# A change to a kernel

A Trainium2 kernel in raw Bass. Each change is traced through the code before it is run; then its result is given, and at the end why.

## The inputs

From the reference program:

~~~python
kernel_name = 'mk_gnn_resnorm_d4_gnn_r16_6c43f1'
~~~

The reference program's inputs, by name, type and shape:

~~~text
x: float32 [6250, 64]
src: int32 [200000]
dst: int32 [200000]
edge_attr_16: float32 [200000, 16]
edge_attr_8: float32 [200000, 8]
edge_weight: float32 [200000]
edge_weight1: float32 [200000, 1]
L0_gnn_w1: float32 [2, 64, 64]
L0_gnn_root1: float32 [64, 64]
L0_gnn_b1: float32 [64]
L0_gnn_w2: float32 [2, 64, 64]
L0_gnn_root2: float32 [64, 64]
L0_gnn_b2: float32 [64]
L1_gnn_weight: float32 [256, 64]
L1_gnn_bias: float32 [64]
L1_gnn_trans_weight: float32 [8, 64]
L1_gnn_attention_weight: float32 [64, 1]
L1_gnn_edge_attention_weight: float32 [64, 1]
L1_gnn_agg_weights: float32 [3]
L2_gnn_w1: float32 [64, 16]
L2_gnn_b1: float32 [16]
L2_gnn_w2: float32 [16, 32]
L2_gnn_b2: float32 [32]
L2_gnn_w3: float32 [32, 64]
L2_gnn_b3: float32 [64]
L2_gnn_lw: float32 [128, 64]
L2_gnn_lb: float32 [64]
L3_gnn_Wn: float32 [64, 64]
L3_gnn_We: float32 [16, 64]
L3_gnn_att_src: float32 [64]
L3_gnn_att_dst: float32 [64]
L3_gnn_att_edge: float32 [64]
~~~

## The kernel

This version passes the check below. Parts that the changes do not touch are left out, as marked.

~~~python
from contextlib import ExitStack
import numpy as np
import concourse.bass as bass
from concourse import mybir
from concourse.alu_op_type import AluOpType as ALU
F32 = mybir.dt.float32
BF16 = mybir.dt.bfloat16
I32 = mybir.dt.int32
ACT = mybir.ActivationFunctionType
AX = mybir.AxisListType
P = 128
N = 6250
C = 64
E = 200000
J = -(-N // P)
NP = P * J
B = 16
T = -(-E // (P * 2 * B)) * 2 * B
EP = P * T
IT = T // (2 * B)
LAST = (N - 1) // J
REST = N - LAST * J
LABELS, EDIM = 8, 16
BIG = 1.0e30
ROUND = 12582912.0
GROUP = 4
PAIR = (0, 4, 8, 7)
PAIRS = GROUP * (GROUP + 1) // 2
RANKED = B // 2
SENT = 1 + C + LABELS
RUN = C + LABELS + 2 * C
SLICE = 16
GROUP_SLOTS = 7
PICKS = {16: 5, 32: 6}
CLASSES = 4
CLASS = -(-J // CLASSES)
class Chain:
    def __init__(self, eng, sem, base=0):
        self.eng, self.sem, self.n = eng, sem, base
# ... lines 40 to 45 left out
        self.sem, self.base = sem, 0
def flat(ap):
    return ap.rearrange("p a b -> p (a b)")
def offsets(ap):
    return bass.IndirectOffsetOnAxis(ap=ap, axis=0)
def dense(nc, sig, xs, weights, out, width, store=None, bias=None, block=None, scope=None, prepare=None, ready=0):
    G = GROUP_SLOTS
    GROUPS = J // G
    with ExitStack() as ctx:
        ctx = scope or ctx
        uid = nc.next_id()
        K = len(xs)
        k_dims = [w.shape[0] for w in weights]
        def sb(name, shape):
            return [ctx.enter_context(nc.sbuf_tensor(f"{name}{uid}_{b}", shape, F32)) for b in range(2)]
        xin = [sb(f"xin{k}_", [P, G, d]) for k, d in enumerate(k_dims)]
        xt = [sb(f"xt{k}_", [d, G, P]) for k, d in enumerate(k_dims)]
        tp = [ctx.enter_context(nc.psum_tensor(f"tp{uid}_{k}", [P, 8, P], F32)) for k in range(K)]
        slot = next(s for s in (64, 128, 256) if width <= s)
        ACCS = 2 if 2 * K + slot // 32 <= 8 and block is None else 1
        acc = [ctx.enter_context(nc.psum_tensor(f"acc{uid}_{b}", [P, 8, slot], F32)) for b in range(ACCS)]
        block = block or ctx.enter_context(nc.Block())
        dve_s = sig["dve_step"]
        dve_base, prepared = dve_s.base, [0]
        copied, turned, turned_sb, product, saved, moved = (sig[n] for n in ("copied", "turned", "turned_sb", "product", "saved", "moved"))
# ... lines 71 to 152 left out
                        ins = nc.tensor.transpose(tp[k][0:k_dims[k], g, :], xin[k][b][:, g, :], sig["ident"][:])
# ... lines 154 to 169 left out
            def _(sp):
                def send(i, b):
                    sp.wait_ge(saved.sem, saved.base + i + 1)
                    sp.dma_start(store[:, bass.ds(i * G, G), :], out[:, bass.ds(i * G, G), 0:store.shape[2]]).then_inc(moved.sem, 16)
                each_group(sp, send)
                sp.wait_ge(moved.sem, moved.base + 16 * GROUPS)
# ... lines 176 to 178 left out
def complete_and_fetch(nc, sig, carries, final, n_sum, width, fix_at, running, ends, agg, beside=None, groups=()):
    link, step_pen, use_pen = carries
# ... lines 181 to 184 left out
        ps = ctx.enter_context(nc.psum_tensor(f"pcarry{uid}", [P, 512], F32))
# ... lines 186 to 188 left out
        block = ctx.enter_context(nc.Block())
        fetched, pe_s, dve_s = sig["fetched"], sig["pe_step"], sig["dve_step"]
# ... lines 191 to 205 left out
        def _(pe):
            nc.tensor.matmul(ps[:, 0:n_sum], link[:], final[:, 0:n_sum], start=True, stop=True).then_inc(pe_s.sem, 1)
            if n_max:
                nc.tensor.transpose(pt[0:n_max, 0:P], final[:, n_sum:width], sig["ident"][:]).then_inc(pe_s.sem, 1)
                pe.wait_ge(dve_s.sem, dve_s.base + 4)
                nc.tensor.transpose(pt[:, P:P + n_max], run[0:n_max, 0:P], sig["ident"][0:n_max, 0:n_max]).then_inc(pe_s.sem, 1)
# ... lines 212 to 233 left out
def spread(ap, n):
    return ap.unsqueeze(2).broadcast_to([ap.shape[0], ap.shape[1], n])
def repeat(ap, n):
    return ap.unsqueeze(1).broadcast_to([ap.shape[0], n, ap.shape[1]])
def carry_masks(nc, sig, first, last, link, step_pen, use_pen, block=None, scope=None, ready=None):
    with ExitStack() as ctx:
        uid = nc.next_id()
        ctx = scope or ctx
        diag = ctx.enter_context(nc.sbuf_tensor(f"diag{uid}", [P, P], F32))
        near = ctx.enter_context(nc.sbuf_tensor(f"near{uid}", [P, 2 * P], F32))
        ps = ctx.enter_context(nc.psum_tensor(f"pmask{uid}", [P, 512], F32))
        block = block or ctx.enter_context(nc.Block())
        pe_s, dve_s = sig["pe_step"], sig["dve_step"]
        @block.tensor
        def _(pe):
            pe.wait_ge(dve_s.sem, dve_s.base + 1)
            nc.tensor.matmul(ps[:, 0:P], sig["ones"][:], diag[:], start=True, stop=True).then_inc(pe_s.sem, 1)
            pe.wait_ge(dve_s.sem, dve_s.base + 4)
            nc.tensor.matmul(ps[:, P:3 * P], sig["ones"][:], near[:], start=True, stop=True).then_inc(pe_s.sem, 1)
# ... lines 253 to 257 left out
            step(nc.vector.tensor_scalar(diag[:], sig["ident"][:], first, None, ALU.mult))
# ... lines 259 to 267 left out
def node_ranges(nc, sig, cnt, begin, end_row, begin_row, block=None, scope=None):
    with ExitStack() as ctx:
        uid = nc.next_id()
        ctx = scope or ctx
        upto = ctx.enter_context(nc.sbuf_tensor(f"upto{uid}", [P, J], F32))
        has = ctx.enter_context(nc.sbuf_tensor(f"has{uid}", [P, J], F32))
        tmp = ctx.enter_context(nc.sbuf_tensor(f"rtmp{uid}", [P, J], F32))
        ps = ctx.enter_context(nc.psum_tensor(f"pbefore{uid}", [P, 512], F32))
        block = block or ctx.enter_context(nc.Block())
        pe_s, dve_s = sig["pe_step"], sig["dve_step"]
        @block.tensor
        def _(pe):
            pe.wait_ge(dve_s.sem, dve_s.base + 1)
            nc.tensor.matmul(ps[:, 0:1], sig["upper"][:], upto[:, J - 1:J], start=True, stop=True).then_inc(pe_s.sem, 1)
# ... lines 282 to 295 left out
def layer_norm(nc, sig, y, out, block=None, scope=None, prepare=None):
    with ExitStack() as ctx:
        uid = nc.next_id()
        ctx = scope or ctx
# ... lines 300 to 302 left out
        block = block or ctx.enter_context(nc.Block())
        act_s, dve_s = sig["act_step"], sig["dve_step"]
# ... lines 305 to 324 left out
        def _(act):
            for cut, made in zip(cuts, variances):
                act.wait_ge(dve_s.sem, made)
                nc.scalar.activation(std[:, cut], s[:, cut], ACT.Sqrt).then_inc(act_s.sem, 1)
        act_s.base += len(cuts)
def spline_pass(nc, sig, table, width, edge, running, final, zeros, cleared=()):
    count, ranked, extra = "count" in edge, edge.get("ranked"), "extra" in edge
    rank = ranked is not None
    per = 2 + B + 2 * count + 4 * rank
    with ExitStack() as ctx:
        uid = nc.next_id()
        def sb(name, shape, dt=F32):
            return ctx.enter_context(nc.sbuf_tensor(f"{name}{uid}", shape, dt))
        def pair(name, shape, dt=F32):
            return [sb(f"{name}{h}_", shape, dt) for h in range(2)]
        def sem(name):
            return ctx.enter_context(nc.semaphore(f"{name}{uid}"))
        index = pair("index", [P, B], I32)
        weight = pair("weight", [P, B])
        keep = pair("keep", [P, B])
        rows = pair("rows", [P, B, 2 * C])
        msg = pair("msg", [P, B, width])
# ... lines 347 to 350 left out
        stepped = sem("stepped")
# ... lines 352 to 357 left out
        if rank:
# ... lines 359 to 364 left out
            p_seen = ctx.enter_context(nc.psum_tensor(f"p_seen{uid}", [P, 512], F32))
            p_turn = ctx.enter_context(nc.psum_tensor(f"p_turn{uid}", [P, 8, P], BF16))
            p_same = ctx.enter_context(nc.psum_tensor(f"p_same{uid}", [P, 12, P], F32))
            p_look = ctx.enter_context(nc.psum_tensor(f"p_look{uid}", [P, RANKED, C], F32))
            turned, turned_sb, same, same_sb, summed, seen_sb, looked = (sem(n) for n in ("turned", "turned_sb", "same", "same_sb", "summed", "seen_sb", "looked"))
        block = ctx.enter_context(nc.Block())
        running_v = running[0:EP, :].rearrange("(p t) c -> p t c", p=P)
        INIT = per
# ... lines 373 to 386 left out
        def _(pool):
            with pool.Fori(0, IT) as i:
                for h in range(2):
                    pool.wait_ge(indexed[h], i + 1)
                    pool.sem_inc(sig["rounds"].sem, 1)
                    for k in range(B):
                        pool.indirect_dma_start(out=rows[h][:, k, :], out_offset=None, in_=table,
                                                in_offset=offsets(index[h][:, k:k + 1])).then_inc(gathered[h], 16)
# ... lines 395 to 470 left out
                        nc.tensor.matmul(p_seen[:, 0:J], sig["ident"][:], seen[q % 2][:], start=True, stop=False)
# ... lines 472 to 512 left out
                    def step(ins):
                        ins.then_inc(stepped, 1)
                        n[0] += 1
                    def after():
                        dve.wait_ge(stepped, INIT + per * (2 * i + h) + n[0])
# ... lines 518 to 544 left out
        block = ctx.enter_context(nc.Block())
# ... lines 546 to 560 left out
def graph_pass(nc, sig, table, width, edge, parts, running, final, zeros):
# ... lines 562 to 566 left out
    per = 2 + 2 * N_PICKS + 1 + CHAIN
    INIT = 2 * per
# ... lines 569 to 571 left out
    with ExitStack() as ctx:
        uid = nc.next_id()
        def sb(name, shape, dt=F32):
            return ctx.enter_context(nc.sbuf_tensor(f"{name}{uid}", shape, dt))
        def pair(name, shape, dt=F32):
            return [sb(f"{name}{h}_", shape, dt) for h in range(2)]
        def sem(name):
            return ctx.enter_context(nc.semaphore(f"{name}{uid}"))
        index = pair("index", [P, GATHERED], I32)
        weight, keep = pair("weight", [P, B]), pair("keep", [P, B])
# ... lines 582 to 584 left out
        rows, msg = (pair(n, [P, B, width]) for n in ("rows", "msg"))
        run = pair("run", [P, 1 + B, width])
        both, two, held = sb("both", [P, B // 2]), sb("two", [P, B // 2, width]), sb("held", [P, B // 2, width])
        picked = [sb(f"picked{k}_", [P, SLICE, CLASS]) for k in range(3)]
        p_turn = ctx.enter_context(nc.psum_tensor(f"p_turn{uid}", [P, 2, 8, P], BF16))
        p_slots = ctx.enter_context(nc.psum_tensor(f"p_slots{uid}", [P, N_PICKS, 512], F32))
        gathered, stored, indexed, staged = ([sem(f"{n}{h}_") for h in range(2)] for n in ("gathered", "stored", "indexed", "staged"))
        stepped, turned, turned_sb, looked = (sem(n) for n in ("stepped", "turned", "turned_sb", "looked"))
        block = ctx.enter_context(nc.Block())
        running_v = running[0:EP, :].rearrange("(p t) c -> p t c", p=P)
        @block.sync
        def _(sp):
            for h in range(2):
                cut = slice(h * width // 2, (h + 1) * width // 2)
# ... lines 599 to 606 left out
        def _(pool):
            with pool.Fori(0, IT) as i:
                for h in range(2):
                    pool.wait_ge(indexed[h], i + 1)
                    pool.sem_inc(sig["rounds"].sem, 1)
                    for k in range(GATHERED):
                        pool.indirect_dma_start(out=rows[h][:, ON_CHIP + k, :], out_offset=None, in_=table,
                                                in_offset=offsets(index[h][:, k:k + 1])).then_inc(gathered[h], 16)
# ... lines 615 to 639 left out
        def _(pe):
            def turn(n, h, k):
# ... lines 642 to 646 left out
                for q in range(CLASSES):
                    ins = nc.tensor.transpose(p_turn[:, k % 2, q, :], one_lo[h][:, k, q * P:(q + 1) * P], sig["ident_b"][:])
                ins.then_inc(turned, 1)
            def multiply(n, h, k):
                pe.wait_ge(turned_sb, ON_CHIP * n + k + 1)
                for c in range(SLICES):
                    m = k * SLICES + c
                    pe.wait_ge(stepped, INIT + per * (n - 1) + picked_at(0, m))
                    for q in range(CLASSES):
                        for part_no, part in enumerate(parts):
                            ins = nc.tensor.matmul(p_slots[:, m, 0:CLASS * SLICE], lo_t[h][:, k, q, :], flat(part[:, c, q * CLASS:(q + 1) * CLASS, :]),
# ... lines 658 to 679 left out
                    def step(ins):
                        ins.then_inc(stepped, 1)
                        n[0] += 1
                    def after(back=0):
                        dve.wait_ge(stepped, INIT + per * (2 * i + h) + n[0] - back)
# ... lines 685 to 718 left out
def spread_to_edges(nc, sig, block, node_rows, begin_row, edge_rows, table, first_key, first_rows, saved=0):
# ... lines 720 to 722 left out
        def _(pool):
            for j in range(J):
                if saved and j % 7 == 0:
                    pool.wait_ge(sig["saved"].sem, saved + j // 7 + 1)
                pool.indirect_dma_start(out=edge_rows, out_offset=offsets(begin_row[:, j:j + 1]), in_=node_rows[:, j, :], in_offset=None,
                                        bounds_check=EP - 1, oob_is_err=False).then_inc(fetched.sem, 16)
            pool.wait_ge(moved.sem, moved.base)
            pool.indirect_dma_start(out=first_rows[:], out_offset=None, in_=table, in_offset=offsets(first_key)).then_inc(fetched.sem, 16)
            pool.wait_ge(fetched.sem, fetched.base + 16 * (J + 1))
        fetched.base += 16 * (J + 1)
def attention_pass(nc, sig, table, edge, labels, label_rows, node_rows, first_rows, w_label, w_label_att, running, final, sent, zeros):
    KEY, OUT0, LABEL0, IN0, EF0, WIDE = 0, 1, 1 + C, SENT, SENT + C, SENT + 2 * C
    SUMS = LABELS + C
    per = 1 + B + 11 + 2 * B
    with ExitStack() as ctx:
        def sb(name, shape, dt=F32):
            return ctx.enter_context(nc.sbuf_tensor(name, shape, dt))
        def pair(name, shape, dt=F32):
            return [sb(f"{name}{h}", shape, dt) for h in range(2)]
        def sem(name):
            return ctx.enter_context(nc.semaphore(name))
        index, place = pair("a_index", [P, B], I32), pair("a_place", [P, B], I32)
        keep, pen, rank, key = pair("a_keep", [P, B]), pair("a_pen", [P, B]), pair("a_rank", [P, B]), pair("a_key", [P, B])
        rows = pair("a_rows", [P, B, 2 * C + 1])
# ... lines 747 to 749 left out
        score = pair("a_score", [P, B])
        label_score, att = pair("a_label_score", [P, B]), pair("a_att", [P, B])
        msg = pair("a_msg", [P, B, WIDE])
        run = pair("a_run", [P, B, RUN])
        p_label = [ctx.enter_context(nc.psum_tensor(f"a_p_label{h}", [P, B, C], F32)) for h in range(2)]
        p_score = [ctx.enter_context(nc.psum_tensor(f"a_p_score{h}", [P, 512], F32)) for h in range(2)]
        gathered, stored, staged, indexed, loaded, scattered = ([sem(f"a_{n}{h}") for h in range(2)] for n in ("gathered", "stored", "staged", "indexed", "loaded", "scattered"))
        stepped, labelled, activated = sem("a_stepped"), sem("a_labelled"), sem("a_activated")
        block = ctx.enter_context(nc.Block())
        running_v = running[0:EP, :].rearrange("(p t) c -> p t c", p=P)
        node_rows_v = node_rows[0:EP, :].rearrange("(p t) c -> p t c", p=P)
        INIT = 2 * per
        PLACED = 1 + B + 11
        @block.sync
        def _(sp):
# ... lines 765 to 771 left out
            for h in range(2):
                cut = slice(h * RUN // 2, (h + 1) * RUN // 2)
# ... lines 774 to 833 left out
        def _(pe):
            with pe.Fori(0, IT) as i:
                for h in range(2):
                    pe.wait_ge(loaded[h], 48 * (i + 1))
                    pe.wait_ge(stepped, INIT + per * (2 * i + h - 1))
                    for k in range(B):
                        edges = label[h][:, k * P:(k + 1) * P]
                        nc.tensor.matmul(p_label[h][:, k, :], edges, w_label, start=True, stop=True)
                        ins = nc.tensor.matmul(p_score[h][:, k:k + 1], edges, w_label_att, start=True, stop=True)
                    ins.then_inc(labelled, 1)
        @block.vector
        def _(dve):
# ... lines 846 to 851 left out
                    def step(ins):
                        ins.then_inc(stepped, 1)
                        n[0] += 1
                    def after(back=0):
                        dve.wait_ge(stepped, INIT + per * (2 * i + h) + n[0] - back)
# ... lines 857 to 900 left out
            nc.vector.tensor_copy(final[:], run[1][:, B - 1, :]).then_inc(stepped, 1)
def source_pass(nc, sig, block, ctx, sent, w_labels, running, final, zeros):
    SUMS = C + LABELS
    PRODUCTS = B * C // 512
    per = 4 + 2 * B
    KEPT = 4
    def sb(name, shape, dt=F32):
        return ctx.enter_context(nc.sbuf_tensor(name, shape, dt))
    def pair(name, shape, dt=F32):
        return [sb(f"{name}{h}", shape, dt) for h in range(2)]
    def sem(name):
        return ctx.enter_context(nc.semaphore(name))
    rows = pair("s_rows", [P, B, SENT])
    msg = pair("s_msg", [P, B, LABELS + 2 * C])
    run = pair("s_run", [P, B, RUN])
    keep, pen = pair("s_keep", [P, B]), pair("s_pen", [P, B])
    label, label_t = sb("s_label", [P, B, LABELS]), sb("s_label_t", [B * LABELS, P])
    last_key = sb("s_last_key", [P, 1])
    p_turn = ctx.enter_context(nc.psum_tensor("s_p_turn", [P, 512], F32))
    p_ef = ctx.enter_context(nc.psum_tensor("s_p_ef", [P, B, C], F32))
    loaded, stored = ([sem(f"s_{n}{h}") for h in range(2)] for n in ("loaded", "stored"))
    stepped, copied, taken, turned, turned_sb, projected, peaked = (
        sem(f"s_{n}") for n in ("stepped", "copied", "taken", "turned", "turned_sb", "projected", "peaked"))
    running_v = running[0:EP, :].rearrange("(p t) c -> p t c", p=P)
    sent_v = sent.rearrange("(p t) c -> p t c", p=P)
    INIT = 2 * per
    @block.sync
    def _(sp):
        for h in range(2):
            cut = slice(h * RUN // 2, (h + 1) * RUN // 2)
            sp.dma_start(running[EP:EP + 1, cut], zeros[0:1, cut]).then_inc(stored[h], 16)
        with sp.Fori(0, IT) as i:
            for h in range(2):
                sp.wait_ge(stepped, INIT + per * (2 * i + h + 1))
                sp.dma_start(running_v[:, bass.ds((2 * i + h) * B, B), :], run[h][:]).then_inc(stored[h], 16)
        for h in range(2):
            sp.wait_ge(stored[h], 16 * (IT + 1))
    @block.scalar
    def _(act):
        def load(h, n):
            act.dma_start(rows[h][:], sent_v[:, bass.ds(n * B, B), :]).then_inc(loaded[h], 16)
        def messages(h, i):
            n = 2 * i + h
            act.wait_ge(loaded[h], 16 * (i + 1))
            act.wait_ge(turned, n + 1)
            nc.scalar.activation(label[:], rows[h][:, :, 1 + C:SENT], ACT.Copy).then_inc(taken, 1)
            act.wait_ge(turned, n + 2)
            nc.scalar.activation(label_t[:], p_turn[:, 0:P], ACT.Copy).then_inc(turned_sb, 1)
            act.wait_ge(stepped, INIT + per * (n - 1))
            nc.scalar.activation(msg[h][:, :, 0:LABELS], rows[h][:, :, 1 + C:SENT], ACT.Copy).then_inc(copied, 1)
            nc.scalar.activation(msg[h][:, :, LABELS:SUMS], rows[h][:, :, 1:1 + C], ACT.Copy).then_inc(copied, 1)
            for m in range(PRODUCTS):
                act.wait_ge(projected, PRODUCTS * n + m + 1)
                cut = slice(m * B // PRODUCTS, (m + 1) * B // PRODUCTS)
                nc.scalar.activation(msg[h][:, cut, SUMS:SUMS + C], p_ef[:, cut, :], ACT.Copy).then_inc(peaked, 1)
        act.sem_inc(turned, 1)
# ... lines 957 to 967 left out
    def _(pe):
        pe.sem_inc(peaked, PRODUCTS)
        with pe.Fori(0, IT) as i:
            for h in range(2):
# ... lines 972 to 975 left out
                nc.tensor.transpose(p_turn[:, 0:P], flat(label[:]), sig["ident"][:]).then_inc(turned, 1)
                pe.wait_ge(turned_sb, n + 1)
                for m in range(PRODUCTS):
                    cut = slice(m * B // PRODUCTS, (m + 1) * B // PRODUCTS)
                    nc.tensor.matmul(flat(p_ef[:, cut, :]), label_t[:], flat(w_labels[:, cut, :]), start=True, stop=True).then_inc(projected, 1)
    @block.vector
    def _(dve):
# ... lines 983 to 985 left out
        with dve.Fori(0, IT) as i:
            for h in range(2):
                n = [0]
                def step(ins):
                    ins.then_inc(stepped, 1)
                    n[0] += 1
                def after(back=0):
                    dve.wait_ge(stepped, INIT + per * (2 * i + h) + n[0] - back)
                dve.wait_ge(loaded[h], 16 * (i + 1))
# ... lines 995 to 1003 left out
                for k in range(B):
# ... lines 1005 to 1007 left out
                    step(nc.vector.scalar_tensor_tensor(run[h][:, k, 0:SUMS], before[:, 0:SUMS], keep[h][:, k:k + 1], msg[h][:, k, 0:SUMS], ALU.mult, ALU.add))
                    if k:
                        after(1)
                    step(nc.vector.scalar_tensor_tensor(run[h][:, k, SUMS:RUN], before[:, SUMS:RUN], pen[h][:, k:k + 1], msg[h][:, k, LABELS:LABELS + 2 * C], ALU.add, ALU.max))
# ... lines 1012 to 1020 stand in the diff
        def pair(name, shape, dt=F32):
            return [sb(f"{name}{h}", shape, dt) for h in range(2)]
        def sem(name):
# ... lines 1024 to 1049 stand in the diff
            sp.dma_start(running[EP:EP + 1, :], zeros[0:1, 0:W]).then_inc(stored[0], 16)
            load(0, 0)
            load(1, 1)
            with sp.Fori(0, IT - 1) as i:
# ... lines 1054 to 1061 left out
        def _(pool):
            with pool.Fori(0, IT) as i:
                for h in range(2):
                    pool.wait_ge(indexed[h], i + 1)
                    pool.wait_ge(stepped, INIT + per * (2 * i + h - 2) + MADE)
                    pool.sem_inc(sig["rounds"].sem, 1)
                    for k in range(B):
                        pool.indirect_dma_start(out=rows[h][:, k, :], out_offset=None, in_=table,
                                                in_offset=offsets(index[h][:, k:k + 1])).then_inc(gathered[h], 16)
        @block.scalar
        def _(act):
            def stage_index(h, at):
                nc.scalar.copy(index[h][:], edge["src"][:, bass.ds(at, B)]).then_inc(indexed[h], 1)
            def stage(h, at):
                nc.scalar.activation(keep[h][:], edge["keep"][:, bass.ds(at, B)], ACT.Copy)
                nc.scalar.activation(at_dst[h][:], edge["at_dst"][:, bass.ds(at, B)], ACT.Copy).then_inc(staged[h], 1)
            stage_index(0, 0)
            stage_index(1, B)
            stage(0, 0)
# ... lines 1081 to 1105 stand in the diff
            nc.vector.memset(top[1][:, B:B + 1], -BIG).then_inc(stepped, INIT - 1)
            with dve.Fori(0, IT) as i:
                for h in range(2):
                    n = [0]
                    def step(ins):
                        ins.then_inc(stepped, 1)
                        n[0] += 1
                    def after(back=0):
                        dve.wait_ge(stepped, INIT + per * (2 * i + h) + n[0] - back)
                    dve.wait_ge(staged[h], i + 1)
# ... lines 1116 to 1126 stand in the diff
                    step(nc.vector.tensor_scalar(bounded[h][:], score[h][:], -1.0e9, None, ALU.max))
                    after()
                    step(nc.vector.tensor_tensor_scan(top[h][:, 1:1 + B], pen[h][:], bounded[h][:], top[h][:, 0:1], ALU.add, ALU.max))
                    after()
                    step(nc.vector.tensor_tensor(exps[h][:, 0:B], score[h][:], top[h][:, 1:1 + B], ALU.subtract))
# ... lines 1132 to 1142 stand in the diff
                        before = run[h][:, k - 1, 0:S] if k else run[1 - h][:, B - 1, 0:S]
                        after()
                        step(nc.vector.scalar_tensor_tensor(run[h][:, k, 0:S], before, factor[h][:, B + k:B + k + 1], msg[h][:, k, :], ALU.mult, ALU.add))
                    step(nc.vector.tensor_copy(run[h][:, :, S], top[h][:, 1:1 + B]))
                    assert n[0] == per, n
# ... lines 1148 to 1154 stand in the diff
        fixed, diag, tops, weight_t, weight = sb("m_fixed", [P, W]), sb("m_diag", [P, P]), sb("m_tops", [P, P]), sb("m_weight_t", [P, P]), sb("m_weight", [P, P])
        top, neg, scale = sb("m_top", [P, 1]), sb("m_neg", [P, 1]), sb("m_scale", [P, 1])
        ps = ctx.enter_context(nc.psum_tensor("m_ps", [P, 512], F32))
        pt = ctx.enter_context(nc.psum_tensor("m_pt", [P, 512], F32))
        block = ctx.enter_context(nc.Block())
        fetched, pe_s, act_s, dve_s = sig["fetched"], sig["pe_step"], sig["act_step"], sig["dve_step"]
        @block.gpsimd
        def _(pool):
            pool.indirect_dma_start(out=fixed[:], out_offset=None, in_=running, in_offset=offsets(fix_at[:])).then_inc(fetched.sem, 16)
            pool.wait_ge(dve_s.sem, dve_s.base + 8)
            pool.indirect_dma_start(out=running, out_offset=offsets(fix_at[:]), in_=fixed[:], in_offset=None).then_inc(fetched.sem, 16)
            pool.wait_ge(fetched.sem, fetched.base + 32)
            for j in range(J):
                pool.indirect_dma_start(out=agg[:, j, :], out_offset=None, in_=running, in_offset=offsets(ends[:, j:j + 1])).then_inc(groups[j // GROUP_SLOTS].sem, 16)
# ... lines 1169 to 1171 left out
        def _(pe):
            nc.tensor.transpose(pt[:, 0:P], link[:], sig["ident"][:]).then_inc(pe_s.sem, 1)
            pe.wait_ge(dve_s.sem, dve_s.base + 1)
            nc.tensor.matmul(ps[:, 0:P], sig["ones"][:], diag[:], start=True, stop=True).then_inc(pe_s.sem, 1)
            pe.wait_ge(act_s.sem, act_s.base + 1)
            nc.tensor.transpose(pt[:, P:2 * P], weight_t[:], sig["ident"][:]).then_inc(pe_s.sem, 1)
            pe.wait_ge(dve_s.sem, dve_s.base + 7)
            nc.tensor.matmul(ps[:, P:P + S], weight[:], final[:, 0:S], start=True, stop=True).then_inc(pe_s.sem, 1)
        @block.scalar
        def _(act):
            act.wait_ge(dve_s.sem, dve_s.base + 6)
            nc.scalar.activation(weight_t[:], tops[:], ACT.Exp, bias=neg[:]).then_inc(act_s.sem, 1)
            nc.scalar.activation(scale[:], fixed[:, S:W], ACT.Exp, bias=neg[:]).then_inc(act_s.sem, 1)
        @block.vector
        def _(dve):
            step = Chain(dve, dve_s.sem, dve_s.base)
            step(nc.vector.tensor_scalar(diag[:], sig["ident"][:], final[:, S:W], None, ALU.mult))
            dve.wait_ge(pe_s.sem, pe_s.base + 2)
# ... lines 1190 to 1195 left out
            dve.wait_ge(pe_s.sem, pe_s.base + 3)
            step(nc.vector.tensor_copy(weight[:], pt[:, P:2 * P]))
            dve.wait_ge(pe_s.sem, pe_s.base + 4)
# ... lines 1199 to 1207 left out
def on_vector(nc, sig, body, block=None):
    with ExitStack() as ctx:
        block = block or ctx.enter_context(nc.Block())
        @block.vector
        def _(dve):
            step = Chain(dve, sig["dve_step"].sem, sig["dve_step"].base)
            body(step)
            sig["dve_step"].base = step.n
def on_groups(nc, sig, prepare, block):
    @block.vector
    def _(dve):
        step = Chain(dve, sig["dve_step"].sem, sig["dve_step"].base)
        for g in range(J // GROUP_SLOTS):
            prepare(dve, step, g, slice(g * GROUP_SLOTS, (g + 1) * GROUP_SLOTS))
        sig["dve_step"].base = step.n
def moves(nc, sig, copies, block=None, after=0):
    with ExitStack() as ctx:
        block = block or ctx.enter_context(nc.Block())
        moved = sig["moved"]
        @block.sync
        def _(sp):
            if after:
                sp.wait_ge(sig["dve_step"].sem, after)
            for to, of in copies:
# ... lines 1232 to 1238 stand in the diff
    with ExitStack() as ctx:
        def dram(name, shape):
            return nc.dram_tensor(name, shape, F32, kind="Internal").ap()
        def sb(name, shape, dt=F32, scope=ctx):
            return scope.enter_context(nc.sbuf_tensor(name, shape, dt))
        sig = {n: Signal(ctx.enter_context(nc.semaphore(n))) for n in
               ("copied", "turned", "turned_sb", "product", "saved", "fetched", "pe_step", "act_step", "dve_step", "pool_step", "moved", "rounds")}
        groups = [Signal(ctx.enter_context(nc.semaphore(f"fetched_group{g}"))) for g in range(J // GROUP_SLOTS)]
        spline_table = dram("spline_table", [NP, 2 * C])
        att_table = dram("att_table", [NP, 2 * C + 1])
# ... lines 1249 to 1255 stand in the diff
            return table.rearrange("(p j) c -> p j c", p=P)
        def steps(rows):
            return rows.rearrange("(p t) c -> p t c", p=P)
        with nc.Block() as block:
            @block.sync
            def _(sp):
                for name in ("copied", "turned", "turned_sb", "product", "saved"):
                    sp.sem_inc(sig[name].sem, 2)
                    sig[name].base = 2
# ... lines 1265 to 1269 left out
        zeros = sb("zeros", [P, max(B, J - REST) * C])
        src_i = sb("src_i", [P, T + 2 * B], I32)
        keep = sb("keep", [P, T + B])
# ... lines 1273 to 1275 left out
        first_dst, first_dst_f, last_dst_f, fix_dst = sb("first_dst", [P, 1], I32), sb("first_dst_f", [P, 1]), sb("last_dst_f", [P, 1]), sb("fix_dst", [P, 1], I32)
        link, step_pen, use_pen = sb("link", [P, P]), sb("step_pen", [P, P]), sb("use_pen", [P, P])
        xs = sb("xs", [P, J, C])
        y = sb("y", [P, J, C])
        final = sb("final", [P, 4 * C])
        cnt_dst, cnt_src, begin_dst, begin_src = (sb(n, [P, J]) for n in ("cnt_dst", "cnt_src", "begin_dst", "begin_src"))
        end_dst, first_at, end_src = (sb(n, [P, J], I32) for n in ("end_dst", "first_at", "end_src"))
        r_dst, r_src, ew_sum, dinv = (sb(n, [P, J]) for n in ("r_dst", "r_src", "ew_sum", "dinv"))
# ... lines 1284 to 1288 left out
        w1, w2, w3 = sb("gw1s", [C, 16]), sb("gw2s", [16, 32]), sb("gw3s", [32, C])
        gb = [sb(f"gb{k}", [P, c]) for k, c in enumerate((16, 32, C))]
# ... lines 1291 to 1297 stand in the diff
            (twt[:, 2 * LABELS:3 * LABELS], trans_t), (ea[:], edge_att), (att_b[:], att.broadcast_to([P, C])), (mix[:], agg_weights.broadcast_to([P, 3])),
            *((w_labels[k * LABELS:(k + 1) * LABELS, k, :], trans) for k in range(B)),
            (w1[:], gw1), (w2[:], gw2), (w3[:], gw3), (gb[0][:], gb1.broadcast_to([P, 16])), (gb[1][:], gb2.broadcast_to([P, 32])),
            (gb[2][:], gb3.broadcast_to([P, C])), (lws[0][:], lw[0:C, :]), (lws[1][:], lw[C:2 * C, :]), (lbs[:], lb.broadcast_to([P, C])),
# ... lines 1302 to 1385 left out
        with ExitStack() as tmp:
# ... lines 1387 to 1389 left out
            for k in range(2):
                node_rows, to = (xs, h) if k == 0 else (h, y)
                width = C + 1 if k == 0 else C
                edge = {"src": src_i, "keep": keep, "weight": u_s, "src_lo": src_lo, "src_hi": src_hi, "rank": rank, "seen": cnt_src, "ranked": k * RANKED}
# ... lines 1394 to 1397 left out
                with ExitStack() as fetch:
# ... lines 1399 to 1401 left out
                    def mean_and_own(dve, step, g, cut):
                        dve.wait_ge(groups[g].sem, groups[g].base)
# ... lines 1404 to 1429 left out
        with ExitStack() as tmp:
# ... lines 1431 to 1433 left out
            with ExitStack() as rows:
                t1 = sb("t1", [P, J, 2 * C + 1], F32, rows)
                with ExitStack() as c2:
                    ps = c2.enter_context(nc.psum_tensor("p_label_att", [P, 512], F32))
                    block = c2.enter_context(nc.Block())
                    act_s, pe_s, dve_s = sig["act_step"], sig["pe_step"], sig["dve_step"]
                    TABLE, SHIFTED, DEGREES = dve_s.base + 4, dve_s.base + 6, dve_s.base + 9
                    @block.scalar
                    def _(act):
                        act.wait_ge(dve_s.sem, SHIFTED)
                        nc.scalar.activation(mix[:], mix[:], ACT.Exp).then_inc(act_s.sem, 1)
                        act.wait_ge(dve_s.sem, DEGREES)
                        nc.scalar.activation(dinv[:], ew_sum[:], ACT.Sqrt).then_inc(act_s.sem, 1)
                    @block.tensor
                    def _(pe):
                        nc.tensor.matmul(ps[0:LABELS, 0:1], twt[:, 0:LABELS], ea[:], start=True, stop=True).then_inc(pe_s.sem, 1)
                        nc.tensor.matmul(ps[0:2 * LABELS, C:2 * C], twt[:, 0:2 * LABELS], w_ef[:, 0, :], start=True, stop=False)
                        nc.tensor.matmul(ps[0:2 * LABELS, C:2 * C], twt[:, LABELS:3 * LABELS], w_ef[:, 1, :], start=False, stop=True).then_inc(pe_s.sem, 1)
# ... lines 1452 to 1475 left out
                        step(V.tensor_tensor(lws[0][:], lws[0][:], sig["ident"][0:C, 0:C], ALU.add))
# ... lines 1477 to 1511 left out
                def _(pool):
                    pool.wait_ge(dve_s.sem, dve_s.base + 1)
                    pool.indirect_dma_start(out=end_first[:], out_offset=None, in_=range_table, in_offset=offsets(first_src[:])).then_inc(fetched.sem, 16)
                @block.vector
                def _(dve):
                    step = Chain(dve, dve_s.sem, dve_s.base)
                    step(V.tensor_copy(first_src[:], ends[:, 0:1]))
                    step(V.tensor_scalar(chunk_end[:], chunk_row[:], float(T), None, ALU.add))
                    dve.wait_ge(fetched.sem, fetched.base + 16)
                    step(V.tensor_tensor(fix_src[:], end_first[:], chunk_end[:], ALU.min))
                    dve_s.base = step.n
# ... lines 1523 to 1545 left out
        with ExitStack() as tmp:
            widths = (16, 16, 32)
            t = [sb(f"gt{k}", [P, J, c], F32, tmp) for k, c in enumerate(widths)]
            agg = [sb(f"gagg{k}", [P, J, c], F32, tmp) for k, c in enumerate(widths)]
            x2, x3, x4 = sb("x2", [P, J, 16], F32, tmp), sb("x3", [P, J, 32], F32, tmp), sb("x4", [P, J, C], F32, tmp)
            def convolve(k, make, beside):
                c = widths[k]
                with ExitStack() as split:
                    parts = [sb(f"part{k}_{n}", [P, c // SLICE, CLASSES * CLASS, SLICE], BF16, split) for n in range(3)]
                    store_and_split(nc, sig, make, t[k], c, nodes(gcn_table[k]), parts)
                    edge = {"src": src_i, "src_key": src_key, "src_slot": src_hi, "keep": keep, "weight": ew_s}
                    graph_pass(nc, sig, gcn_table[k], c, edge, parts, running[c], final, zeros)
                def own_part(dve, step, g, cut):
                    dve.wait_ge(groups[g].sem, groups[g].base)
# ... lines 1560 to 1586 left out
        with ExitStack() as tmp:
            t3 = sb("t3", [P, J, C + 2], F32, tmp)
            first_rows = sb("first_rows3", [P, C + 2], F32, tmp)
# ... lines 1590 to 1607 stand in the diff
                block = scope.enter_context(nc.Block())
                saved = sig["saved"].base
                dense(nc, sig, [xs], [wns[:]], t3, C + 2, nodes(soft_table), block=block, scope=scope)
                spread_to_edges(nc, sig, block, t3[:, :, C + 1:C + 2], first_at, begun_s, soft_table, first_dst[:], first_rows, saved)
            moves(nc, sig, [(begun[:], begun_s.rearrange("(p t) c -> p (t c)", p=P))])
            def held(step):
# ... lines 1614 to 1632 stand in the diff
    from concourse.bass_utils import run_bass_kernel_spmd
    def chunks(name, fill):
        a = np.asarray(inputs[name]).reshape(E)
        return np.concatenate([a, np.full(EP - E, fill, a.dtype)]).reshape(P, T)
    def steps(name):
        a = np.asarray(inputs[name])
        a = np.concatenate([a, np.zeros((EP - E, a.shape[1]), a.dtype)])
        return np.ascontiguousarray(a.reshape(P, T, -1).transpose(2, 1, 0)).reshape(a.shape[1], T * P)
    def rows(name):
        a = np.asarray(inputs[name])
        return np.concatenate([a, np.zeros((EP - E, a.shape[1]), a.dtype)]).reshape(P, T, -1)
# ... lines 1644 to 1646 left out
        return plain(name).reshape(1, -1)
    def turned(name):
        return np.ascontiguousarray(np.asarray(inputs[name]).T)
# ... lines 1650 to 1656 stand in the diff
        "att": row("L1_gnn_attention_weight"), "edge_att": plain("L1_gnn_edge_attention_weight"), "agg_weights": row("L1_gnn_agg_weights"),
        "gw1": plain("L2_gnn_w1"), "gb1": row("L2_gnn_b1"), "gw2": plain("L2_gnn_w2"), "gb2": row("L2_gnn_b2"),
        "gw3": plain("L2_gnn_w3"), "gb3": row("L2_gnn_b3"), "lw": plain("L2_gnn_lw"), "lb": row("L2_gnn_lb"),
        "wn": plain("L3_gnn_Wn"), "wn_t": turned("L3_gnn_Wn"), "we": plain("L3_gnn_We"), "we_t": turned("L3_gnn_We"),
# ... lines 1661 to 1668 left out
~~~

## The check

Each version is built for the chip and then run in the instruction-level simulator with its race detector on. The run must end, and the outputs must be finite and agree with the reference within bounds. A version can fail by a data race, a semaphore race, a deadlock, NaN or inf, wrong values, a read of memory that it has not written, or a refusal by the build. The simulator fills memory that was never written with NaN and refuses most reads of bytes that still belong to an earlier tile. The race detector takes semaphore waits and drains, with what follows from them, as order. Queue order serves between TensorE's matmuls and transposes, except in the row-tile case below; on another engine it does not order a compute instruction's write after an earlier compute instruction's read, whatever the distance. It also counts as data races, when nothing orders them, two engines on one PSUM bank and 32-partition quadrant, reads included; two matmuls from different row tiles of one tiling mode into one bank and quadrant; and two Pool instructions in which different Q7 cores both read or both write the same 16 partitions, the cores being counted from each operand's start partition. A wait on an engine's compute instruction covers its earlier compute instructions. Most reads of SBUF or PSUM bytes last written under another tensor's name are refused, padding included.

## Change 1, to the kernel above

~~~diff
--- before.py
+++ after.py
@@ -1012,9 +1012,10 @@
                 assert n[0] == per, n
         dve.wait_ge(stepped, INIT + per * 2 * IT)
         nc.vector.tensor_copy(final[:, 0:RUN], run[1][:, B - 1, :]).then_inc(stepped, 1)
-def softmax_pass(nc, sig, table, edge, attrs, w_edge, w_edge_att, running, final, zeros):
-    per = 13 + B + 1
-    S, W = C + 1, C + 2
+def softmax_pass(nc, sig, table, edge, attr_rows, w_row, running, final, zeros):
+    S, W = C + 1 + EDIM, C + 2 + EDIM
+    SCORED, MADE = 12, 13
+    per = MADE + 2 + B + 1
     with ExitStack() as ctx:
         def sb(name, shape, dt=F32):
             return ctx.enter_context(nc.sbuf_tensor(name, shape, dt))
@@ -1024,26 +1025,24 @@
             return ctx.enter_context(nc.semaphore(name))
         index = pair("e_index", [P, B], I32)
         keep, pen, at_dst = pair("e_keep", [P, B]), pair("e_pen", [P, B]), pair("e_at_dst", [P, B])
-        rows = pair("e_rows", [P, B, W])
-        attr = pair("e_attr", [EDIM, B * P])
+        rows = pair("e_rows", [P, B, C + 2])
+        attr = pair("e_attr", [P, B, EDIM])
+        weighted = sb("e_weighted", [P, B, EDIM])
         edge_score, score, bounded = pair("e_edge_score", [P, B]), pair("e_score", [P, B]), pair("e_bounded", [P, B])
         top = pair("e_top", [P, 1 + B])
         exps = pair("e_exps", [P, 2 * B])
         factor = pair("e_factor", [P, 2 * B])
         msg = pair("e_msg", [P, B, S])
         run = pair("e_run", [P, B, W])
-        p_edge = [ctx.enter_context(nc.psum_tensor(f"e_p_edge{h}", [P, B, C], F32)) for h in range(2)]
-        p_score = [ctx.enter_context(nc.psum_tensor(f"e_p_score{h}", [P, 512], F32)) for h in range(2)]
         gathered, stored, staged, indexed, loaded = ([sem(f"e_{n}{h}") for h in range(2)] for n in ("gathered", "stored", "staged", "indexed", "loaded"))
-        stepped, projected, activated = sem("e_stepped"), sem("e_projected"), sem("e_activated")
+        stepped, activated = sem("e_stepped"), sem("e_activated")
         block = ctx.enter_context(nc.Block())
         running_v = running[0:EP, :].rearrange("(p t) c -> p t c", p=P)
         INIT = 2 * per
-        MADE = 11
         @block.sync
         def _(sp):
             def load(h, n):
-                sp.dma_start(attr[h][:], attrs[:, bass.ds(n * (B * P), B * P)]).then_inc(loaded[h], 16)
+                sp.dma_start(attr[h][:], attr_rows[:, bass.ds(n * B, B), :]).then_inc(loaded[h], 16)
             def store(h, i):
                 sp.wait_ge(stepped, INIT + per * (2 * i + h + 1))
                 sp.dma_start(running_v[:, bass.ds((2 * i + h) * B, B), :], run[h][:]).then_inc(stored[h], 16)
@@ -1081,25 +1080,12 @@
             with act.Fori(0, IT) as i:
                 for h in range(2):
                     n = 2 * i + h
-                    act.wait_ge(projected, n + 1)
-                    nc.scalar.activation(edge_score[h][:], p_score[h][:, 0:B], ACT.Copy).then_inc(activated, 1)
                     act.wait_ge(stepped, INIT + per * n)
                     stage(1 - h, (n + 1) * B)
-                    act.wait_ge(stepped, INIT + per * n + 10)
+                    act.wait_ge(stepped, INIT + per * n + SCORED)
                     nc.scalar.activation(factor[h][:], exps[h][:], ACT.Exp).then_inc(activated, 1)
                     act.wait_ge(gathered[h], 16 * B * (i + 1))
                     stage_index(h, (n + 2) * B)
-        @block.tensor
-        def _(pe):
-            with pe.Fori(0, IT) as i:
-                for h in range(2):
-                    pe.wait_ge(loaded[h], 16 * (i + 1))
-                    pe.wait_ge(stepped, INIT + per * (2 * i + h - 1))
-                    for k in range(B):
-                        edges = attr[h][:, k * P:(k + 1) * P]
-                        nc.tensor.matmul(p_edge[h][:, k, :], edges, w_edge, start=True, stop=True)
-                        ins = nc.tensor.matmul(p_score[h][:, k:k + 1], edges, w_edge_att, start=True, stop=True)
-                    ins.then_inc(projected, 1)
         @block.vector
         def _(dve):
             nc.vector.memset(run[1][:, B - 1, :], 0.0).then_inc(stepped, 1)
@@ -1116,11 +1102,15 @@
                     step(nc.vector.tensor_scalar(pen[h][:], keep[h][:], BIG, -BIG, ALU.mult, ALU.add))
                     after()
                     step(nc.vector.tensor_copy(top[h][:, 0:1], top[1 - h][:, B:B + 1]))
+                    dve.wait_ge(loaded[h], 16 * (i + 1))
+                    step(nc.vector.tensor_tensor(weighted[:], attr[h][:], repeat(w_row, B), ALU.mult))
+                    after()
+                    step(nc.vector.tensor_reduce(edge_score[h][:], weighted[:], AX.X, ALU.add))
+                    after()
+                    step(nc.vector.tensor_tensor(edge_score[h][:], edge_score[h][:], at_dst[h][:], ALU.add))
                     dve.wait_ge(gathered[h], 16 * B * (i + 1))
-                    dve.wait_ge(activated, 2 * (2 * i + h) + 1)
-                    step(nc.vector.tensor_tensor(score[h][:], rows[h][:, :, C], at_dst[h][:], ALU.add))
                     after()
-                    step(nc.vector.tensor_tensor(score[h][:], score[h][:], edge_score[h][:], ALU.add))
+                    step(nc.vector.tensor_tensor(score[h][:], rows[h][:, :, C], edge_score[h][:], ALU.add))
                     after()
                     step(nc.vector.scalar_tensor_tensor(score[h][:], score[h][:], 0.2, score[h][:], ALU.mult, ALU.max))
                     after()
@@ -1132,11 +1122,11 @@
                     step(nc.vector.tensor_tensor(exps[h][:, B:2 * B], top[h][:, 0:B], top[h][:, 1:1 + B], ALU.subtract))
                     after()
                     step(nc.vector.scalar_tensor_tensor(exps[h][:, B:2 * B], exps[h][:, B:2 * B], 0.0, pen[h][:], ALU.min, ALU.add))
-                    step(nc.vector.tensor_tensor(msg[h][:, :, 0:C], rows[h][:, :, 0:C], p_edge[h][:], ALU.add))
+                    assert n[0] == SCORED
+                    dve.wait_ge(activated, 2 * i + h + 1)
+                    step(nc.vector.tensor_tensor(msg[h][:, :, 0:C], rows[h][:, :, 0:C], spread(factor[h][:, 0:B], C), ALU.mult))
                     assert n[0] == MADE
-                    dve.wait_ge(activated, 2 * (2 * i + h) + 2)
-                    after()
-                    step(nc.vector.tensor_tensor(msg[h][:, :, 0:C], msg[h][:, :, 0:C], spread(factor[h][:, 0:B], C), ALU.mult))
+                    step(nc.vector.tensor_tensor(msg[h][:, :, C + 1:S], attr[h][:], spread(factor[h][:, 0:B], EDIM), ALU.mult))
                     step(nc.vector.tensor_copy(msg[h][:, :, C], factor[h][:, 0:B]))
                     dve.wait_ge(stored[h], 16 * i + 16 * (h == 0))
                     for k in range(B):
@@ -1148,7 +1138,7 @@
             dve.wait_ge(stepped, INIT + per * 2 * IT)
             nc.vector.tensor_copy(final[:], run[1][:, B - 1, :]).then_inc(stepped, 1)
 def complete_softmax(nc, sig, link, final, fix_at, running, ends, agg, groups, beside):
-    S, W = C + 1, C + 2
+    S, W = C + 1 + EDIM, C + 2 + EDIM
     with ExitStack() as ctx:
         def sb(name, shape):
             return ctx.enter_context(nc.sbuf_tensor(name, shape, F32))
@@ -1232,7 +1222,7 @@
                 sp.dma_start(to, of).then_inc(moved.sem, 16)
             sp.wait_ge(moved.sem, moved.base + 16 * len(copies))
         moved.base += 16 * len(copies)
-def gnn(nc, out, x, src, dst, u, ew, labels, label_rows, attrs, spline1, root1, bias01, spline2, root2, bias02,
+def gnn(nc, out, x, src, dst, u, ew, labels, label_rows, attr_rows, spline1, root1, bias01, spline2, root2, bias02,
         w_att, bias1, trans, trans_t, att, edge_att, agg_weights, gw1, gb1, gw2, gb2, gw3, gb3, lw, lb,
         wn, wn_t, we, we_t, att_src, att_dst, att_edge, stop=None):
     V = nc.vector
@@ -1249,7 +1239,7 @@
         gcn_table = [dram(f"gcn_table{k}", [NP, c]) for k, c in enumerate((16, 16, 32))]
         soft_table = dram("soft_table", [NP, C + 2])
         range_table = dram("range_table", [NP, 1])
-        running = {w: dram(f"running{w}", [EP + 1, w]) for w in (C + 1, C, 16, 32, C + 2)}
+        running = {w: dram(f"running{w}", [EP + 1, w]) for w in (C + 1, C, 16, 32, C + 2 + EDIM)}
         running_dst, running_src = dram("running_dst", [EP + 1, RUN]), dram("running_src", [EP + 1, RUN])
         begun_x, begun_s, sent = dram("begun_x", [EP, C]), dram("begun_s", [EP, 1]), dram("sent", [EP, SENT])
         def nodes(table):
@@ -1291,7 +1281,7 @@
         lws = [sb(f"lws{k}", [C, C]) for k in range(2)]
         lbs = sb("lbs", [P, C])
         wns, wnt, a_cols = sb("wns", [C, C + 2]), sb("wnt", [C, C]), sb("a_cols", [C, 2])
-        wes, wet, ae, w_edge_att = sb("wes", [EDIM, C]), sb("wet", [C, EDIM]), sb("ae", [C, 1]), sb("w_edge_att", [EDIM, 1])
+        wes, wet, ae, w_edge_att = sb("wes", [EDIM, C]), sb("wet", [C, EDIM]), sb("ae", [C, 1]), sb("w_edge_att", [P, EDIM])
         later_weights = [
             (w_src[:], w_att[0:2 * C, :]), (w_dst[:], w_att[2 * C:4 * C, :]), (w_ef[:, 0, :], w_att[C:2 * C, :]), (w_ef[:, 1, :], w_att[3 * C:4 * C, :]),
             (b1[:], bias1.broadcast_to([P, C])), (tw[:], trans), (twt[:, 0:LABELS], trans_t), (twt[:, LABELS:2 * LABELS], zeros[0:C, 0:LABELS]),
@@ -1590,18 +1580,22 @@
             at_dst, begun = sb("at_dst", [P, T + B], F32, tmp), sb("begun3", [P, T], F32, tmp)
             with ExitStack() as c2:
                 ps = c2.enter_context(nc.psum_tensor("p_edge_att", [P, 512], F32))
+                ae_rows = sb("ae_rows", [C, P], F32, c2)
                 block = c2.enter_context(nc.Block())
                 pe_s, dve_s = sig["pe_step"], sig["dve_step"]
                 @block.tensor
                 def _(pe):
-                    nc.tensor.matmul(ps[0:EDIM, 0:1], wet[:], ae[:], start=True, stop=True).then_inc(pe_s.sem, 1)
-                    nc.tensor.matmul(ps[0:C, 1:3], wnt[:], a_cols[:], start=True, stop=True).then_inc(pe_s.sem, 1)
+                    nc.tensor.matmul(ps[0:C, 0:2], wnt[:], a_cols[:], start=True, stop=True).then_inc(pe_s.sem, 1)
+                    pe.wait_ge(dve_s.sem, dve_s.base + 1)
+                    nc.tensor.matmul(ps[:, C:C + EDIM], ae_rows[:], wet[:], start=True, stop=True).then_inc(pe_s.sem, 1)
                 @block.vector
                 def _(dve):
                     step = Chain(dve, dve_s.sem, dve_s.base)
+                    step(V.tensor_copy(ae_rows[:], ae[:].broadcast_to([C, P])))
+                    dve.wait_ge(pe_s.sem, pe_s.base + 1)
+                    step(V.tensor_copy(wns[:, C:C + 2], ps[0:C, 0:2]))
                     dve.wait_ge(pe_s.sem, pe_s.base + 2)
-                    step(V.tensor_copy(w_edge_att[:], ps[0:EDIM, 0:1]))
-                    step(V.tensor_copy(wns[:, C:C + 2], ps[0:C, 1:3]))
+                    step(V.tensor_copy(w_edge_att[:], ps[:, C:C + EDIM]))
                     dve_s.base = step.n
                 pe_s.base += 2
             with ExitStack() as scope:
@@ -1614,19 +1608,22 @@
                 step(V.memset(at_dst[:, T:T + B], 0.0))
                 step(V.tensor_tensor_scan(at_dst[:, 0:T], keep[:, 0:T], begun[:], first_rows[:, C + 1:C + 2], ALU.mult, ALU.add))
             on_vector(nc, sig, held)
-            softmax_pass(nc, sig, soft_table, {"src": src_i, "keep": keep, "at_dst": at_dst}, attrs, wes[:], w_edge_att[:], running[C + 2], final[:, 0:C + 2], zeros)
-            agg = sb("agg3", [P, J, C + 2], F32, tmp)
+            softmax_pass(nc, sig, soft_table, {"src": src_i, "keep": keep, "at_dst": at_dst}, attr_rows, w_edge_att[:], running[C + 2 + EDIM], final[:, 0:C + 2 + EDIM], zeros)
+            agg = sb("agg3", [P, J, C + 2 + EDIM], F32, tmp)
+            attr_sum = sb("attr_sum", [P, J, EDIM], F32, tmp)
             def normalised(dve, step, g, cut):
                 dve.wait_ge(groups[g].sem, groups[g].base)
                 step(V.tensor_scalar(r_src[:, cut], agg[:, cut, C], 1.0e-8, None, ALU.add))
                 step(V.reciprocal(r_src[:, cut], r_src[:, cut]))
                 step(V.tensor_tensor(y[:, cut, :], agg[:, cut, 0:C], spread(r_src[:, cut], C), ALU.mult))
+                step(V.tensor_tensor(attr_sum[:, cut, :], agg[:, cut, C + 1:C + 1 + EDIM], spread(r_src[:, cut], EDIM), ALU.mult))
                 step(V.tensor_tensor(y[:, cut, :], y[:, cut, :], twice[:, cut, :], ALU.add))
             def after(block, scope):
                 on_vector(nc, sig, lambda step: step(V.tensor_tensor(twice[:], xs[:], xs[:], ALU.add)), block)
-                layer_norm(nc, sig, y, xs, block, scope, normalised)
+                dense(nc, sig, [attr_sum], [wes[:]], y, C, bias=y, block=block, scope=scope, prepare=normalised)
             twice = sb("twice", [P, J, C], F32, tmp)
-            complete_softmax(nc, sig, link, final, fix_dst, running[C + 2], end_dst, agg, groups, after)
+            complete_softmax(nc, sig, link, final, fix_dst, running[C + 2 + EDIM], end_dst, agg, groups, after)
+            layer_norm(nc, sig, y, xs)
         finish()
 def kernel(**inputs):
     import concourse.bacc as bacc
@@ -1650,7 +1647,7 @@
     arrays = {
         "x": plain("x"), "src": chunks("src", NP - 1), "dst": chunks("dst", NP - 1),
         "u": chunks("edge_weight1", 0), "ew": chunks("edge_weight", 0),
-        "labels": steps("edge_attr_8"), "label_rows": rows("edge_attr_8"), "attrs": steps("edge_attr_16"),
+        "labels": steps("edge_attr_8"), "label_rows": rows("edge_attr_8"), "attr_rows": rows("edge_attr_16"),
         "spline1": plain("L0_gnn_w1"), "root1": plain("L0_gnn_root1"), "bias01": row("L0_gnn_b1"),
         "spline2": plain("L0_gnn_w2"), "root2": plain("L0_gnn_root2"), "bias02": row("L0_gnn_b2"),
         "w_att": plain("L1_gnn_weight"), "bias1": row("L1_gnn_bias"), "trans": plain("L1_gnn_trans_weight"), "trans_t": turned("L1_gnn_trans_weight"),
~~~

### Trace

1. The diff, hunk by hunk.
 - `softmax_pass` signature: `S` becomes 81 and `W` 82; `SCORED, MADE = 12, 13`; `per = MADE + 2 + B + 1` = 32.
 - Buffers: `rows` stays 66 wide, `attr` becomes `[P, B, EDIM]`, a single `weighted` is added. `p_edge`, `p_score` and `projected` go.
 - Sync: `load` reads `attr_rows`.
 - ACT: the `edge_score` copy goes; the Exp waits for `SCORED`.
 - PE: its whole block goes.
 - DVE: `weighted`, the reduce and the `at_dst` add come in; `msg` becomes rows times factor, plus an attribute part.
 - `complete_softmax`: `S` and `W` widen.
 - `gnn`: `running` has a width of 82, and `w_edge_att` is `[P, EDIM]`.
 - `p_edge_att` block: new `ae_rows`, matmul order, waits and reads of `ps`.
 - Tail: `attr_sum`, a `dense` beside the completion, `layer_norm` afterwards. Host: `attr_rows`.

2. Step count. The DVE steps are pen 1, top copy 2, weighted 3, reduce 4, at_dst add 5, row score 6, leaky 7, bounded 8, scan 9, exps 10, 11 and 12. That agrees with `assert n[0] == SCORED`. Row message 13 is `MADE`. The attribute message is 14, the factor copy 15, the 16 runs end at 31 and the top copy is 32, which equals `per`. `INIT` is 64, and the memsets add 1 and 63.

3. Does the single `weighted` race between trips? Step 3 writes it and step 4 reads it, followed by `after()`, which waits for the step 4 count. The next write comes a whole trip later, past that wait. The same wait style separates the reduce from the in-place add into `edge_score`.

4. Is `attr[h]` loaded in time, and not overwritten early? With PE gone, DVE takes over `dve.wait_ge(loaded[h], 16 * (i + 1))`: 16 on trip 0, 784 on trip 48. The reload call is in left-out lines, so its wait is not seen. `store` waits for `INIT + per * (2 * i + h + 1)`, a count reached only after step 14, the last read of `attr`; whether the reload follows it cannot be settled from the print.

5. ACT and pool. `activated` now gets one increment per half, and DVE waits for `2 * i + h + 1`: 1, 2, ..., 98. The Exp reads `exps` after count 12, hence after both of its halves. `factor[h]` is rewritten two halves later, behind a `stepped` wait that covers the earlier reads. Pool waits for `INIT + per * (2 * i + h - 2) + MADE`: 13 for the first half, 45 for the second. From i = 1 this covers step 13, the last read of `rows[h]`. The removed `projected` wait guarded the removed PSUM read.

6. Layout. `msg` has rows in 0:64, factor at 64, attributes in 65:81, all written before the first run. The maximum sits at `run[..., S]`, column 81, and `final[:, S:W]` picks it up. `final` has 256 columns. `ps[:, P:P + S]` ends at 209 of 512. The row EP is zeroed through `zeros[0:1, 0:W]`.

7. The `p_edge_att` block. `ps` is `[P, 512]` in F32, 2048 bytes, so columns 0:2 and 64:80 share one bank. PE runs:
 - `matmul(ps[0:C, 0:2], wnt[:], a_cols[:])`, raising pe to base + 1;
 - `pe.wait_ge(dve_s.sem, dve_s.base + 1)`;
 - `matmul(ps[:, C:C + EDIM], ae_rows[:], wet[:])`, raising pe to base + 2.

 DVE runs `tensor_copy(ae_rows[:], ...)`, raising dve to base + 1. It then waits for pe base + 1, runs `tensor_copy(wns[:, C:C + 2], ps[0:C, 0:2])`, and waits for pe base + 2 only after that.

8. Can the second matmul overlap the copy into `wns`? The matmul needs dve base + 1, which is the `ae_rows` copy. The DVE read needs pe base + 1, which is the first matmul. Both conditions are met without either party having waited for the other. The matmul's output spans 128 partitions, quadrants 0 to 3; the read covers partitions 0 to 63, quadrants 0 and 1 of the same bank.

9. Does another line order them? The Chain can only make DVE wait on its own counter. The DVE wait for base + 2 stands after the read, and PE has no wait for base + 2 of `dve_s`. The old block had DVE wait for pe base + 2 before either read, so no matmul was left running. The Trainium skill's PSUM page says that a TensorE write and a VectorE read in one bank and quadrant collide even at different columns, so the disjoint columns do not help. The missing order is in the program, not in a chance timing.

10. Remaining places, briefly. `ae[:].broadcast_to([C, P])` is a legal step-0 read. The product, `ae_rows` transposed times `wet`, gives the attention row on all 128 partitions, as `repeat(w_row, B)` needs. The tail's `dense` takes 2 banks of `tp` and 1 of `acc` beside `m_ps` and `m_pt`, 5 in all. How `dense` applies `bias=y` is left out. In SBUF, `attr` shrinks from 16384 to 2048 bytes per partition, more than `weighted`, `msg` and `run` add during the pass.

11. Weighing. The softmax counts hold, and no printed line shows a refusal by the build. The unordered pair on the `p_edge_att` bank stands on every schedule and runs before `softmax_pass`. The forecast is a data race, reported as a PSUM bank conflict between the second matmul and the `wns` copy.

Verdict before the run: it fails with a data race (chance of passing: 5 in 100).

### Result

The version failed with a data race.

~~~text
PsumBankConflict: PSUM bank conflict (core 0): DVE READ(p_edge_att) and the earlier PE WRITE(p_edge_att) both use PSUM bank 0, partitions 0-31, and nothing orders them: the earlier instruction is PE instruction #43490 and engine DVE is only synchronized with PE instructions through #43489.
Prior Instruction I-10647 :  PE Matmult wait:S[dve_step]>=305 out=[dt.float32@p_edge_att_set+64:[[512, 128], [1, 16]]] in=[dt.float32@wet_set:[[16, 64], [1, 16]], dt.float32@ae_rows_set:[[128, 64], [1, 128]]] start_tensor_calc=True stop_tensor_calc=True tile_size=(64, 128) tile_position=(0, 0)  update:S[pe_step]++1
Current Instruction I-10653 : DVE TensorCopy wait:S[pe_step]>=20 out=[dt.float32@wns_set+64:[[66, 64], [1, 2]]] in=[dt.float32@p_edge_att_set:[[512, 64], [1, 2]]]  update:S[dve_step]++1
~~~

## Trying a fix

Steps 8 and 9 found it: I-10647, the matmul into columns 64:80, needs only dve_step 305, while I-10653, the wns copy, waits for pe_step 20, one short. The repair waits for base + 2 (21) before both reads, as the old block did.

~~~diff
--- before.py
+++ after.py
@@ -1593,7 +1593,6 @@
                     step = Chain(dve, dve_s.sem, dve_s.base)
                     step(V.tensor_copy(ae_rows[:], ae[:].broadcast_to([C, P])))
-                    dve.wait_ge(pe_s.sem, pe_s.base + 1)
+                    dve.wait_ge(pe_s.sem, pe_s.base + 2)
                     step(V.tensor_copy(wns[:, C:C + 2], ps[0:C, 0:2]))
-                    dve.wait_ge(pe_s.sem, pe_s.base + 2)
                     step(V.tensor_copy(w_edge_att[:], ps[:, C:C + EDIM]))
                     dve_s.base = step.n
~~~

Both matmuls have completed before either DVE read of p_edge_att. No circular wait arises: the ae_rows copy that the second matmul needs stands before the DVE wait. Step counts and buffers stay the same. The remaining risk is a second fault hidden behind the first, in the left-out reload of attr or in dense with bias=y beside the completion. The printed softmax counts agree, so a pass is likely. Chance of passing: 84 in 100.

The patched version passed the check.

The run confirms that the one moved wait clears the bank conflict and that no second fault that the check finds was hidden behind it; the patched version was not run on a chip. The patch cures the fault. Another place to mend is PE, where the second matmul could wait for `dve_s.base + 2`, the end of that copy.

## Why change 1 failed

The rule that decides the case is the check's own: two engines on one PSUM bank and 32-partition quadrant need an order between them, reads included. On a chip an actual overlap would raise `PSUM_COLLISION` and mostly give the reader wrong data, here `wns`; whether the two overlap in time there is not run. Before the change, DVE waited for both matmuls ahead of either read, and neither matmul depended on a DVE step.

The trace in hindsight. The forecast was right. Steps 8 and 9 decided it: step 8 set the two waits side by side, and step 9 checked that no other wait orders the second matmul and the read. Step 3 is false in one detail: `weighted` is a single buffer that every half writes, so its next write comes one half later, not a whole trip later; the `after()` behind the reduce still orders the two, so its conclusion stands. Step 4 left the reload of `attr` open because its call is not printed, and step 10 left open how `dense` applies `bias=y`. The lines stay unseen, but the patched version passed the check with both in place, so neither hid a fault that the check finds.

To carry over. When a change moves a matmul, or a wait around it, and another engine reads or writes the same PSUM bank and 32-partition quadrant, check that the two are ordered, whatever the columns. Either direction serves: the read waits for the matmul, or the matmul waits for the read.
